# A change to a kernel

A Trainium2 kernel in raw Bass. Each change is traced through the code before it is run; then its result is given, and at the end why.

## The inputs

From the reference program:

~~~python
kernel_name = 'mk_sandwich_d1_jaxref_r8_3402b3'
~~~

The reference program's inputs, by name, type and shape:

~~~text
L0_attn_x: float32 [16, 512, 128]
L0_attn_W_xproj: float32 [129, 128]
L0_attn_dt_bias: float32 [1]
L0_attn_A_log: float32 [1]
L0_attn_D: float32 [1]
L0_ffn_wqkv: float32 [2, 128, 1536]
L0_ffn_q_scale: float32 [2, 64]
L0_ffn_k_scale: float32 [2, 64]
L0_ffn_wo: float32 [2, 512, 128]
L0_ffn_ln_g: float32 [2, 128]
L0_ffn_ln_b: float32 [2, 128]
L0_ffn_w1: float32 [2, 128, 682]
L0_ffn_b1: float32 [2, 682]
L0_ffn_w2: float32 [2, 341, 128]
L0_ffn_b2: float32 [2, 128]
~~~

## The kernel

This version passes the check below. Parts that the changes do not touch are left out, as marked.

~~~python
from contextlib import ExitStack
import numpy as np
import concourse.bass as bass
from concourse import mybir
F32 = mybir.dt.float32
BF16 = mybir.dt.bfloat16
ALU = mybir.AluOpType
ACT = mybir.ActivationFunctionType
AX = mybir.AxisListType
P = 128
D = 128
STATE = 64
HEADS, DH, WIN = 8, 64, 64
INNER = HEADS * DH
QK_SCALE = 8.0
NEG = -1.0e30
# ... lines 17 to 20 left out
def shape_constants(tokens):
    k = np.arange(P)
    ident = (k[:, None] == k[None, :]).astype(np.float32)
# ... lines 24 to 28 left out
    own = np.where(j <= i, 0.0, NEG)
    prev = np.where(j >= i, 0.0, NEG)
    first = np.concatenate([own, np.full_like(prev, NEG)], axis=1).astype(np.float32)
# ... lines 32 to 44 left out
    def rows(a):
        return a.reshape(tokens // P, P, 2 * DH).transpose(1, 0, 2).reshape(P, -1)
    return np.ascontiguousarray(
        np.concatenate([ident, upto, later, causal, first, left, right, rows(cosines), rows(sines)], axis=1).astype(np.float32))
def attention_steps(z, layer):
    steps = []
    for m in range(5):
# ... lines 52 to 54 left out
        if m > 0:
            steps += [(name, z, layer, m - 1) for name in ("turn_o", "o_evac", "wo", "wo_add")]
        if m < 4:
            steps += [(name, z, layer, (m, g)) for g in range(2) for name in ("turn_p", "p_evac")]
            steps += [(name, z, layer, m) for name in ("pv", "o_norm")]
    return steps
# ... lines 61 to 67 stand in the diff
    return s + [("down", z, layer, 0), ("resid", z, layer, 0)]
def qkv_steps(z, layer):
# ... lines 70 to 106 left out
def ssd_done(first, z, again):
    if first:
# ... lines 109 to 219 stand in the diff
    BLK = T // P
    DEPTH = wqkv.shape[0]
# ... lines 222 to 224 left out
    assert T == 512 and D == P and SEQS % 2 == 0 and PASSES >= 3
    ctx = ExitStack()
    with ctx:
        def sb(name, shape, dt=F32):
            return ctx.enter_context(nc.sbuf_tensor(name, shape, dt))
# ... lines 230 to 232 left out
        ident, upto, later = cst[:, 0:P], cst[:, P:2 * P], cst[:, 2 * P:3 * P]
# ... lines 234 to 240 left out
        wqkv_s = sb("wqkv_s", [D, DEPTH, 3 * INNER])
        wo_s = sb("wo_s", [P, DEPTH, INNER // P, D])
        w1_s = sb("w1_s", [D, DEPTH, 2 * HID])
        w2_s = sb("w2_s", [P, DEPTH, CHUNKS, D])
        b1_s = sb("b1_s", [P, DEPTH, 2, CHUNKS])
        b2_s = sb("b2_s", [P, DEPTH, D])
# ... lines 247 to 252 left out
        ones = sb("ones", [P, P])
        minus_half = sb("minus_half", [P, BLK])
# ... lines 255 to 268 stand in the diff
        gates = sb("gates", [P, 2, T])
        uT = sb("uT", [P, CHUNKS, T])
        stats = sb("stats", [P, 2, BLK, 6])
        mv = sb("mv", [P, 2, BLK, 2])
# ... lines 273 to 275 left out
        ss = sb("ss", [P, 2 * HEADS, 2])
        ssc = sb("ssc", [P, 2 * HEADS])
        ssl = sb("ssl", [P, 2 * HEADS])
        rnorm = sb("rnorm", [P, 2 * HEADS])
# ... lines 280 to 315 left out
        pM = ps("pM", [P, 2, 512])
        def semaphore(name):
            return ctx.enter_context(nc.semaphore(name))
# ... lines 319 to 325 left out
        s_gate = semaphore("s_gate")
# ... lines 327 to 331 left out
        s_ln_apply = semaphore("s_ln_apply")
# ... lines 333 to 345 left out
        s_resid = semaphore("s_resid")
# ... lines 347 to 358 left out
        s_ssd_proj = semaphore("s_ssd_proj")
# ... lines 360 to 366 stand in the diff
        s_turn_q = semaphore("s_turn_q")
# ... lines 368 to 379 stand in the diff
        s_xn_evac = semaphore("s_xn_evac")
# ... lines 381 to 384 left out
        s_hold = semaphore("s_hold")
# ... lines 386 to 405 left out
            def nth(self, name, k):
                if self.first:
                    return max(k, 0)
                per_pass = sum(s[0] == name for s in PASS)
                return self.section * per_pass + (STRIDE - per_pass + k)
            def so_far(self, name):
                return self.nth(name, sum(s[0] == name for s in self.listed[:self.at]))
            def rest(self, name):
                return STRIDE - sum(s[0] == name for s in self.listed)
# ... lines 415 to 419 left out
        def _(sp):
# ... lines 421 to 428 left out
            for n, src in enumerate((dt_bias, a_log, d_skip)):
                sp.dma_start(ssd_par[:, n:n + 1], src.partition_broadcast(P)).then_inc(s_tables, 16)
# ... lines 431 to 446 left out
            def section(count):
                for name, z, layer, arg, n in count.steps():
                    if name == "v_shift":
                        m = arg
                        sp.wait_ge(s_v_shift, 16 * count.nth("v_shift", n - 1))
                        sp.sem_inc(s_hold, 1)
                        sp.wait_ge(s_v_evac, count.nth("v_evac", n))
                        sp.dma_start(v_even[z][0:WIN, m, :, :], v_odd[z][0:WIN, m, :, :]).then_inc(s_v_shift, 16)
                    elif name == "v_next":
                        m = arg
                        sp.wait_ge(s_v_next, 16 * count.nth("v_next", n - 1))
                        sp.sem_inc(s_hold, 1)
                        sp.wait_ge(s_v_evac, count.so_far("v_evac"))
                        sp.dma_start(v_even[z][WIN:P, m + 1, :, :], v_odd[z][WIN:P, m, :, :]).then_inc(s_v_next, 16)
                    elif name == "load":
                        sp.wait_ge(s_x1_copy, count.so_far("x1_copy"))
                        sp.sem_inc(s_hold, 1)
                        if count.first:
# ... lines 465 to 470 stand in the diff
                        seq = 2 * count.section + (0 if z == 0 else 1 if n == 3 else -1)
                        sp.dma_start(out[seq].rearrange("(m p) d -> p m d", p=P),
                                            outb[z][:, :, :]).then_inc(s_stored[z], 16)
                if count.first:
                    sp.wait_ge(s_v_shift, 16 * count.so_far("v_shift"))
# ... lines 476 to 481 stand in the diff
                    sp.drain().then_inc(s_section, 1)
                    sp.wait_ge(s_section, 5)
                    sp.sem_inc(s_hold, 1)
# ... lines 485 to 495 left out
        def _(pe):
            mm, turn = nc.tensor.matmul, nc.tensor.transpose
            def section(count):
                for name, z, layer, arg, n in count.steps():
                    if name == "turn_x":
                        if count.first:
# ... lines 502 to 504 left out
                        if layer == 0:
                            pe.wait_ge(s_sn_apply, count.nth("sn_apply", ssd_done(count.first, z, n == 5)))
                            pe.wait_ge(s_pv, count.nth("pv", 12 if (n == 5 if count.first else z == 0) else 0))
                            src = xnew[z]
                        else:
                            pe.wait_ge(s_resid, count.nth("resid", 2 + z - count.first))
                            src = xres[z]
# ... lines 512 to 532 stand in the diff
                    elif name == "up_g":
# ... lines 534 to 537 left out
                        mm(pM[0:size, 0, :], w1_s[:, layer, lo:lo + size], hnT[:, :], start=True,
                           stop=True).then_inc(s_up_g, 1)
                    elif name == "up_a":
                        j = arg
                        pe.wait_ge(s_ln_affine, count.so_far("ln_affine"))
                        pe.wait_ge(s_gate, count.nth("gate", n - 1))
                        lo, size = P * j, SIZES[j]
                        mm(pM[0:size, 1, :], w1_s[:, layer, lo:lo + size], hnT[:, :], start=True,
                           stop=True).then_inc(s_up_a, 1)
                    elif name == "down":
                        pe.wait_ge(s_gate, count.so_far("gate"))
# ... lines 549 to 591 left out
                    elif name == "turn_xn":
                        pe.wait_ge(s_sn_apply, count.so_far("sn_apply"))
                        pe.wait_ge(s_wo_add, count.so_far("wo_add"))
# ... lines 595 to 630 left out
                    elif name == "scores":
# ... lines 632 to 637 left out
                        pe.sem_inc(s_hold, 1)
# ... lines 639 to 661 left out
                    elif name == "pv":
# ... lines 663 to 667 left out
                        pe.wait_ge(s_wo_add, count.so_far("wo_add"))
# ... lines 669 to 675 left out
                    elif name == "turn_o":
                        pe.wait_ge(s_o_norm, count.nth("o_norm", n))
                        pe.wait_ge(s_p_evac, count.so_far("p_evac"))
                        for c in range(4):
                            last = turn(pT[:, c * P:(c + 1) * P], o_rows[:, 2 * c:2 * c + 2, :], ident)
                        last.then_inc(s_turn_o, 1)
                    elif name == "wo":
                        pe.wait_ge(s_o_evac, count.nth("o_evac", n))
                        for c in range(4):
                            last = mm(pO[:, 0:D], oT[:, c, :], wo_s[:, layer, c, :], start=c == 0, stop=c == 3)
                        last.then_inc(s_wo, 1)
# ... lines 687 to 697 stand in the diff
                    pe.sem_inc(s_turn_q, count.rest("turn_q"))
# ... lines 699 to 712 left out
                    pe.sem_inc(s_hold, 1)
            pe.wait_ge(s_tables, N_TABLES)
            pe.wait_ge(s_setup, 2)
            turn(pM[:, 0, 0:P], wx_rows[:, :], ident).then_inc(s_wx, 1)
# ... lines 717 to 722 left out
        def _(act):
            activation = nc.scalar.activation
            def copy(out, in_):
                return activation(out, in_, ACT.Copy)
            def section(count):
                def link(ins):
                    ins.then_inc(s_act_chain, 1)
                    act.wait_ge(s_act_chain, count.next_link())
                gelu_loaded = True
                def exponentials():
                    nonlocal gelu_loaded
                    if gelu_loaded:
                        act.sem_inc(s_hold, 1)
                        nc.scalar.preload_act_table_set("natural_log_exp_and_others")
                    gelu_loaded = False
                for name, z, layer, arg, n in count.steps():
                    if name == "shift_lo":
                        act.wait_ge(s_turn_x, count.so_far("turn_x"))
# ... lines 741 to 749 stand in the diff
                                          scale=lng_s[:, layer:layer + 1]).then_inc(s_ln_affine, 1)
                    elif name == "gelu":
                        j = arg
                        act.wait_ge(s_up_g, count.nth("up_g", n))
                        act.wait_ge(s_gate, count.nth("gate", n - 2))
                        size = SIZES[j]
                        gelu_loaded = True
                        activation(gates[0:size, n % 2, :], pM[0:size, 0, :], ACT.Gelu,
# ... lines 758 to 779 left out
                    elif name == "v_evac":
                        m = arg
                        act.wait_ge(s_proj_v, count.nth("proj_v", n))
                        copy(v_odd[z][:, m, :, :],
                             pQ[:, m % 2, :].rearrange("p (h d) -> p h d", h=HEADS)).then_inc(s_v_evac, 1)
                    elif name == "xn_evac":
                        act.wait_ge(s_turn_xn, count.so_far("turn_xn"))
                        copy(xnT[:, :], pO[:, :]).then_inc(s_xn_evac, 1)
                    elif name == "bt_evac":
                        act.wait_ge(s_ssd_proj, count.so_far("ssd_proj"))
                        copy(BT[:, :], pS[0:STATE, 0, :]).then_inc(s_bt_evac, 1)
# ... lines 791 to 814 left out
                    elif name == "p_evac":
                        act.wait_ge(s_turn_p, count.nth("turn_p", n))
                        act.wait_ge(s_pv, count.nth("pv", (n - 1) // 2))
                        copy(probsT[:, (n - 1) % 2, :, :], pT[:, :].rearrange("p (h t) -> p h t", h=4)).then_inc(s_p_evac, 1)
                    elif name == "o_evac":
                        act.wait_ge(s_turn_o, count.nth("turn_o", n))
                        act.wait_ge(s_wo, count.nth("wo", n - 1))
                        copy(oT[:, :, :], pT[:, :].rearrange("p (c t) -> p c t", c=4)).then_inc(s_o_evac, 1)
                act.sem_inc(s_act_chain, CHAIN - count.links)
# ... lines 824 to 830 stand in the diff
                    act.sem_inc(s_rinv, count.rest("rinv"))
# ... lines 832 to 844 left out
                    act.sem_inc(s_hold, 1)
# ... lines 846 to 852 left out
        def _(dve):
            v = nc.vector
            def section(count):
# ... lines 856 to 863 stand in the diff
                        dve.wait_ge(s_proj, count.so_far("proj"))
# ... lines 865 to 884 stand in the diff
                            last = v.bn_aggr(mv[:, n % 2, m, :], stats[:, n % 2, m, :])
                        last.then_inc(s_ln_stats, 1)
                    elif name == "ln_apply":
                        kind = arg
# ... lines 889 to 898 stand in the diff
                            last = v.tensor_tensor(outb[z][:, :, :], x1[z][:, :, :], outb[z][:, :, :], ALU.add)
                        last.then_inc(s_ln_apply, 1)
                    elif name == "sn_stats":
                        kind = arg
                        dve.wait_ge(s_sn_apply, count.nth("sn_apply", n - 1))
                        if kind == "x":
                            dve.wait_ge(s_loaded[z], (1 + (n > 6) if count.first else count.section + 2) * 16)
                        if kind == "y":
                            dve.wait_ge(s_y_off, count.so_far("y_off"))
                        src = {"x": xin[z], "y": y, "1": xin[z]}[kind]
                        for m in range(BLK):
                            ins = v.bn_stats(sn_st[:, n % 2, m, :], src[:, m, :])
                        link(ins)
                        dve.sem_inc(s_hold, 1)
# ... lines 913 to 915 left out
                    elif name == "gate":
# ... lines 917 to 920 left out
                        v.scalar_tensor_tensor(uT[0:size, j, :], pM[0:size, 1, :], b1_s[0:size, layer, 0, j:j + 1],
                                                      gates[0:size, n % 2, :], ALU.add, ALU.mult).then_inc(s_gate, 1)
                    elif name == "resid":
                        dve.wait_ge(s_down, count.so_far("down"))
                        dve.wait_ge(s_resid_bias, count.so_far("resid_bias"))
                        v.tensor_tensor(xres[z][:, :, :], pM[:, 0, :].rearrange("p (m d) -> p m d", m=BLK),
                                               xb[:, :, :], ALU.add).then_inc(s_resid, 1)
# ... lines 928 to 1001 left out
                    elif name == "wo_add":
                        m = arg
                        dve.wait_ge(s_wo, count.so_far("wo"))
                        before = xres[z]
                        if layer == 0:
                            dve.wait_ge(s_ln_apply, count.nth("ln_apply", 0 if count.first else 2 * z))
                            before = xnew[z]
                        v.tensor_tensor(xres[z][:, m, :], before[:, m, :], pO[:, 0:D], ALU.add).then_inc(s_wo_add, 1)
                dve.sem_inc(s_dve_chain, CHAIN - count.links)
# ... lines 1011 to 1017 stand in the diff
                    dve.sem_inc(s_gate, count.rest("gate"))
                    dve.sem_inc(s_resid, count.rest("resid"))
# ... lines 1020 to 1029 left out
                    dve.sem_inc(s_wo_add, count.rest("wo_add"))
                    dve.drain().then_inc(s_section, 1)
                    dve.wait_ge(s_section, 5)
                    dve.sem_inc(s_hold, 1)
            for z in range(2):
# ... lines 1035 to 1041 stand in the diff
            dve.wait_ge(s_tables, N_TABLES)
            v.tensor_copy(ident_h[:, :], ident)
# ... lines 1044 to 1058 left out
            v.tensor_copy(wx_tok[:, 1:1 + STATE], pM[:, 0, 0:STATE]).then_inc(s_wx, 1)
# ... lines 1060 to 1065 left out
        def _(pool):
            g = nc.gpsimd
            def section(count):
                def link(ins):
                    ins.then_inc(s_pool_chain, 1)
                    pool.wait_ge(s_pool_chain, count.next_link())
                for name, z, layer, arg, n in count.steps():
                    if name == "ln_rstd":
                        kind = arg
                        pool.wait_ge(s_ln_stats, count.nth("ln_stats", n))
                        pool.sem_inc(s_hold, 1)
# ... lines 1077 to 1079 left out
                    elif name == "sn_apply":
                        kind = arg
# ... lines 1082 to 1084 left out
                        if kind == "1":
                            pool.wait_ge(s_wo_add, count.so_far("wo_add"))
                        pool.sem_inc(s_hold, 1)
                        link(g.tensor_scalar(sn_veps[:, n % 2, :], sn_mv[:, n % 2, :, 1], LN_EPS, None, ALU.add))
                        link(g.tensor_tensor(sn_r[:, n % 2, :], sn_veps[:, n % 2, :], minus_half[:, 0:BLK], ALU.pow))
                        pool.sem_inc(s_hold, 1)
                        src = {"x": xin[z], "y": y, "1": xin[z]}[kind]
                        dst = {"x": xn, "y": y, "1": xnew[z]}[kind]
# ... lines 1093 to 1099 left out
                    elif name == "x1_copy":
                        pool.wait_ge(s_sn_apply, count.nth("sn_apply", ssd_done(count.first, z, n == 3)))
                        pool.wait_ge(s_ln_apply, count.so_far("ln_apply"))
                        pool.sem_inc(s_hold, 1)
                        g.tensor_copy(x1[z][:, :, :], xin[z][:, :, :]).then_inc(s_x1_copy, 1)
                    elif name == "resid_bias":
                        pool.wait_ge(s_wo_add, count.nth("wo_add", 4 * (n - 1 + count.first)))
                        pool.wait_ge(s_resid, count.so_far("resid"))
# ... lines 1108 to 1125 left out
                if count.first:
# ... lines 1127 to 1130 left out
                    pool.sem_inc(s_resid_bias, count.rest("resid_bias"))
# ... lines 1132 to 1135 left out
                    pool.sem_inc(s_hold, 1)
# ... lines 1137 to 1161 left out
~~~

## The check

Each version is built for the chip and then run in the instruction-level simulator with its race detector on. The run must end, and the outputs must be finite and agree with the reference within bounds. A version can fail by a data race, a semaphore race, a deadlock, NaN or inf, wrong values, a read of memory that it has not written, or a refusal by the build. The simulator fills memory that was never written with NaN and refuses most reads of bytes that still belong to an earlier tile.

## Change 1, to the kernel above

~~~diff
--- before.py
+++ after.py
@@ -61,7 +61,7 @@
 def ln_steps(z, layer, kind):
     return [(n, z, layer, kind) for n in ("ln_stats", "ln_rstd", "ln_apply")]
 def mlp_steps(z, layer):
-    s = [(n, z, layer, 0) for n in ("x_turn", "x_lo", "x_hi", "resid_bias", "turn_h")]
+    s = [(n, z, layer, 0) for n in ("h_shift", "resid_bias")]
     s += ln_steps(z, layer, "h")
     s += [(n, z, layer, 0) for n in ("turn_hn", "ln_affine")]
     s += [(n, z, layer, j) for j in range(CHUNKS) for n in ("up_g", "gelu", "up_a", "gate")]
@@ -109,111 +109,109 @@
         return 9 if again else 3 * (z + 1)
     return 0 if z else 3
 ORDER = [
-    0, 394, 1, 395, 396, 286, 397, 2, 398, 401, 5, 288, 3, 399, 287, 4, 290, 405, 402, 291, 11, 6, 292, 406, 7,
-    413, 407, 409, 8, 9, 12, 293, 403, 294, 14, 414, 417, 10, 13, 295, 15, 415, 408, 296, 16, 298, 418, 17, 20,
-    400, 404, 423, 297, 18, 21, 419, 299, 410, 411, 26, 22, 425, 23, 27, 421, 422, 19, 300, 416, 24, 29, 120,
-    28, 30, 431, 429, 302, 430, 25, 301, 31, 303, 41, 32, 289, 433, 426, 304, 432, 420, 434, 35, 427, 435, 437,
-    436, 42, 33, 36, 438, 37, 38, 34, 441, 439, 39, 442, 306, 305, 44, 449, 40, 43, 307, 46, 451, 443, 45, 308,
-    445, 60, 47, 450, 309, 310, 50, 452, 61, 446, 51, 453, 454, 63, 455, 440, 457, 52, 458, 48, 49, 53, 459, 54,
-    461, 55, 62, 64, 56, 462, 71, 463, 447, 57, 456, 65, 465, 72, 74, 66, 311, 58, 73, 67, 59, 316, 468, 460,
-    466, 68, 312, 318, 469, 470, 467, 317, 69, 471, 75, 320, 474, 70, 321, 412, 472, 76, 77, 475, 473, 86, 87,
-    80, 89, 81, 88, 82, 319, 78, 322, 323, 83, 324, 79, 424, 84, 325, 326, 328, 85, 428, 91, 90, 101, 327, 329,
-    330, 332, 92, 331, 95, 96, 334, 333, 335, 336, 97, 93, 102, 337, 98, 444, 338, 94, 99, 104, 339, 103, 100,
-    448, 476, 106, 105, 478, 464, 477, 479, 483, 107, 480, 110, 484, 108, 111, 481, 121, 112, 487, 485, 113,
-    488, 109, 489, 114, 115, 495, 490, 116, 496, 497, 117, 482, 499, 118, 119, 486, 122, 491, 500, 343, 340,
-    123, 492, 124, 498, 501, 342, 503, 505, 341, 127, 125, 504, 128, 344, 493, 126, 513, 507, 129, 511, 345,
-    131, 514, 130, 512, 346, 502, 515, 347, 516, 517, 519, 508, 520, 132, 509, 348, 349, 506, 518, 523, 521,
-    350, 352, 133, 524, 134, 531, 351, 525, 533, 135, 532, 534, 535, 536, 353, 354, 355, 539, 522, 136, 137,
-    540, 537, 138, 494, 358, 314, 541, 143, 359, 527, 356, 144, 538, 543, 528, 145, 357, 544, 146, 147, 545,
-    360, 139, 529, 550, 552, 148, 542, 547, 361, 149, 548, 154, 551, 155, 150, 362, 549, 553, 151, 554, 156,
-    157, 158, 152, 363, 526, 169, 555, 153, 159, 140, 558, 160, 556, 163, 170, 559, 164, 557, 560, 141, 561,
-    562, 165, 565, 510, 161, 166, 172, 563, 566, 162, 171, 142, 569, 570, 167, 567, 571, 173, 577, 168, 578,
-    564, 581, 174, 582, 579, 546, 184, 568, 580, 573, 574, 175, 583, 178, 585, 179, 315, 185, 203, 586, 584,
-    180, 176, 575, 181, 593, 177, 182, 186, 594, 587, 595, 597, 589, 183, 189, 596, 187, 598, 190, 599, 601,
-    193, 590, 191, 192, 602, 605, 188, 603, 194, 606, 591, 607, 195, 613, 204, 615, 196, 530, 197, 614, 198,
-    616, 617, 618, 600, 199, 621, 619, 200, 201, 202, 609, 364, 622, 623, 205, 604, 366, 610, 620, 611, 365,
-    627, 206, 625, 368, 369, 629, 207, 624, 626, 630, 634, 208, 210, 211, 370, 632, 633, 636, 209, 212, 214,
-    631, 371, 637, 635, 640, 213, 372, 373, 638, 641, 215, 642, 639, 216, 217, 643, 374, 367, 644, 375, 647,
-    376, 645, 218, 651, 378, 576, 377, 648, 219, 220, 380, 653, 379, 221, 381, 382, 649, 226, 652, 227, 383,
-    655, 646, 384, 229, 385, 650, 656, 592, 228, 659, 660, 222, 663, 657, 230, 661, 386, 664, 612, 231, 572,
-    232, 665, 237, 588, 238, 233, 662, 240, 234, 239, 667, 668, 241, 235, 387, 677, 675, 608, 676, 678, 236,
-    242, 252, 669, 671, 243, 313, 679, 680, 223, 246, 666, 683, 224, 247, 248, 628, 253, 684, 681, 244, 249,
-    672, 687, 255, 245, 685, 254, 688, 250, 695, 251, 682, 388, 673, 256, 689, 697, 257, 686, 267, 696, 268,
-    258, 261, 270, 699, 698, 262, 703, 263, 225, 700, 704, 259, 701, 658, 260, 691, 264, 265, 269, 705, 271,
-    266, 272, 273, 707, 654, 389, 702, 708, 674, 692, 276, 277, 390, 693, 670, 709, 690, 274, 278, 279, 706,
-    275, 711, 714, 716, 712, 280, 713, 717, 392, 710, 281, 715, 393, 694, 718, 282, 283, 720, 284, 391, 285,
-    719, 721,
+    0, 382, 1, 383, 384, 286, 385, 2, 386, 389, 5, 3, 387, 4, 393, 390, 288, 11, 6, 289, 394, 7, 401, 395, 397,
+    8, 9, 12, 290, 391, 291, 14, 402, 405, 10, 13, 292, 15, 403, 396, 293, 16, 295, 406, 17, 20, 388, 392, 411,
+    294, 18, 21, 407, 296, 398, 399, 26, 22, 413, 23, 27, 409, 410, 19, 297, 404, 24, 29, 120, 28, 30, 419, 417,
+    299, 418, 25, 298, 31, 300, 41, 32, 287, 421, 414, 301, 420, 408, 422, 35, 415, 423, 425, 424, 42, 33, 36,
+    426, 37, 38, 34, 429, 427, 39, 430, 303, 302, 44, 437, 40, 43, 304, 46, 439, 431, 45, 305, 433, 60, 47, 438,
+    306, 307, 50, 440, 61, 434, 51, 441, 442, 63, 443, 428, 445, 52, 446, 48, 49, 53, 447, 54, 449, 55, 62, 64,
+    56, 450, 71, 451, 435, 57, 444, 65, 453, 72, 74, 66, 308, 58, 73, 67, 59, 313, 456, 448, 454, 68, 309, 457,
+    458, 455, 69, 459, 75, 462, 70, 315, 400, 460, 76, 77, 463, 461, 86, 87, 80, 89, 81, 88, 82, 314, 78, 316,
+    317, 83, 318, 79, 412, 84, 319, 320, 322, 85, 416, 91, 90, 101, 321, 323, 324, 326, 92, 325, 95, 96, 328,
+    327, 329, 330, 97, 93, 102, 331, 98, 432, 332, 94, 99, 104, 333, 103, 100, 436, 464, 106, 105, 466, 452,
+    465, 467, 471, 107, 468, 110, 472, 108, 111, 469, 121, 112, 475, 473, 113, 476, 109, 477, 114, 115, 483,
+    478, 116, 484, 485, 117, 470, 487, 118, 119, 474, 122, 479, 488, 335, 334, 123, 480, 124, 486, 489, 491,
+    493, 127, 125, 492, 128, 481, 126, 501, 495, 129, 499, 336, 131, 502, 130, 500, 337, 490, 503, 338, 504,
+    505, 507, 496, 508, 132, 497, 339, 340, 494, 506, 511, 509, 341, 343, 133, 512, 134, 519, 342, 513, 521,
+    135, 520, 522, 523, 524, 344, 345, 346, 527, 510, 136, 137, 528, 525, 138, 482, 349, 311, 529, 143, 350,
+    515, 347, 144, 526, 531, 516, 145, 348, 532, 146, 147, 533, 351, 139, 517, 538, 540, 148, 530, 535, 352,
+    149, 536, 154, 539, 155, 150, 353, 537, 541, 151, 542, 156, 157, 158, 152, 354, 514, 169, 543, 153, 159,
+    140, 546, 160, 544, 163, 170, 547, 164, 545, 548, 141, 549, 550, 165, 553, 498, 161, 166, 172, 551, 554,
+    162, 171, 142, 557, 558, 167, 555, 559, 173, 565, 168, 566, 552, 569, 174, 570, 567, 534, 184, 556, 568,
+    561, 562, 175, 571, 178, 573, 179, 312, 185, 203, 574, 572, 180, 176, 563, 181, 581, 177, 182, 186, 582,
+    575, 583, 585, 577, 183, 189, 584, 187, 586, 190, 587, 589, 193, 578, 191, 192, 590, 593, 188, 591, 194,
+    594, 579, 595, 195, 601, 204, 603, 196, 518, 197, 602, 198, 604, 605, 606, 588, 199, 609, 607, 200, 201,
+    202, 597, 355, 610, 611, 205, 592, 598, 608, 599, 615, 206, 613, 357, 617, 207, 612, 614, 618, 622, 208,
+    210, 211, 358, 620, 621, 624, 209, 212, 214, 619, 359, 625, 623, 628, 213, 360, 361, 626, 629, 215, 630,
+    627, 216, 217, 631, 362, 356, 632, 363, 635, 364, 633, 218, 639, 366, 564, 365, 636, 219, 220, 368, 641,
+    367, 221, 369, 370, 637, 226, 640, 227, 371, 643, 634, 372, 229, 373, 638, 644, 580, 228, 647, 648, 222,
+    651, 645, 230, 649, 374, 652, 600, 231, 560, 232, 653, 237, 576, 238, 233, 650, 240, 234, 239, 655, 656,
+    241, 235, 375, 665, 663, 596, 664, 666, 236, 242, 252, 657, 659, 243, 310, 667, 668, 223, 246, 654, 671,
+    224, 247, 248, 616, 253, 672, 669, 244, 249, 660, 675, 255, 245, 673, 254, 676, 250, 683, 251, 670, 376,
+    661, 256, 677, 685, 257, 674, 267, 684, 268, 258, 261, 270, 687, 686, 262, 691, 263, 225, 688, 692, 259,
+    689, 646, 260, 679, 264, 265, 269, 693, 271, 266, 272, 273, 695, 642, 377, 690, 696, 662, 680, 276, 277,
+    378, 681, 658, 697, 678, 274, 278, 279, 694, 275, 699, 702, 704, 700, 280, 701, 705, 380, 698, 281, 703,
+    381, 682, 706, 282, 283, 708, 284, 379, 285, 707, 709,
 ]
 FIRST_ORDER = [
-    0, 1, 2, 3, 4, 7, 8, 5, 6, 11, 9, 10, 12, 13, 14, 15, 16, 17, 18, 19, 20, 21, 22, 414, 415, 23, 416, 417,
-    421, 418, 419, 422, 425, 24, 420, 426, 427, 429, 25, 433, 428, 423, 437, 434, 424, 435, 430, 332, 26, 436,
-    438, 439, 27, 29, 30, 31, 441, 28, 432, 442, 34, 449, 32, 431, 443, 33, 450, 451, 445, 453, 35, 452, 454,
-    455, 457, 461, 36, 446, 458, 37, 440, 38, 459, 447, 462, 469, 471, 463, 470, 472, 473, 456, 333, 465, 474,
-    39, 40, 477, 475, 41, 466, 460, 478, 42, 479, 46, 467, 47, 481, 448, 48, 476, 43, 482, 480, 49, 50, 51, 483,
-    468, 485, 44, 52, 57, 488, 489, 58, 444, 59, 486, 490, 53, 492, 54, 464, 60, 484, 45, 55, 493, 56, 491, 496,
-    498, 61, 497, 487, 62, 494, 495, 499, 500, 503, 501, 72, 502, 507, 504, 63, 66, 508, 505, 67, 514, 509, 73,
-    506, 515, 519, 516, 511, 68, 517, 64, 520, 74, 512, 521, 75, 523, 513, 69, 65, 70, 518, 71, 524, 76, 531,
-    533, 532, 525, 522, 77, 78, 527, 534, 87, 535, 81, 539, 88, 536, 82, 537, 79, 528, 89, 540, 510, 83, 543,
-    90, 529, 84, 80, 541, 85, 545, 544, 91, 551, 553, 552, 86, 106, 107, 554, 109, 92, 555, 547, 538, 93, 96,
-    556, 559, 97, 98, 526, 560, 542, 557, 99, 94, 558, 108, 95, 110, 561, 530, 100, 563, 101, 102, 548, 549,
-    565, 117, 103, 111, 118, 567, 562, 568, 564, 112, 104, 105, 546, 113, 570, 119, 336, 114, 571, 572, 337,
-    120, 115, 550, 338, 116, 340, 573, 574, 341, 121, 122, 132, 123, 342, 126, 166, 133, 575, 569, 124, 127,
-    134, 128, 343, 576, 125, 129, 344, 345, 135, 130, 339, 131, 346, 577, 136, 347, 348, 566, 349, 137, 147,
-    350, 352, 138, 141, 351, 353, 142, 354, 356, 143, 355, 167, 148, 150, 144, 357, 139, 140, 358, 149, 359,
-    145, 151, 578, 146, 580, 152, 579, 581, 153, 582, 156, 583, 585, 157, 584, 154, 158, 586, 155, 159, 589,
-    590, 160, 587, 161, 597, 591, 162, 601, 163, 164, 165, 598, 168, 599, 602, 593, 360, 588, 169, 603, 594,
-    170, 600, 362, 605, 361, 173, 364, 607, 606, 595, 174, 175, 613, 615, 614, 592, 609, 616, 365, 617, 176,
-    618, 172, 608, 366, 621, 604, 367, 619, 610, 363, 171, 620, 178, 368, 622, 177, 369, 625, 179, 623, 611,
-    180, 626, 370, 372, 633, 371, 624, 634, 181, 637, 635, 627, 374, 182, 183, 373, 638, 636, 641, 639, 375,
-    642, 184, 378, 189, 643, 376, 334, 190, 379, 645, 629, 191, 640, 192, 644, 377, 647, 380, 646, 193, 630,
-    652, 194, 631, 649, 654, 335, 381, 185, 200, 201, 650, 195, 651, 653, 196, 655, 197, 186, 203, 202, 628,
-    656, 382, 383, 657, 198, 660, 204, 215, 661, 199, 205, 658, 206, 662, 663, 216, 659, 209, 664, 667, 187,
-    210, 665, 211, 668, 669, 666, 207, 596, 208, 218, 212, 217, 671, 188, 672, 673, 213, 612, 679, 219, 214,
-    680, 648, 681, 683, 220, 675, 670, 676, 230, 684, 685, 221, 677, 224, 689, 674, 222, 225, 687, 226, 688,
-    231, 227, 632, 223, 249, 695, 682, 691, 228, 696, 229, 697, 232, 686, 698, 699, 233, 700, 235, 703, 701,
-    236, 239, 692, 693, 704, 678, 237, 238, 250, 707, 234, 240, 705, 708, 241, 717, 242, 709, 715, 694, 716,
-    243, 702, 719, 718, 723, 720, 724, 244, 245, 246, 706, 721, 725, 722, 711, 247, 248, 384, 385, 729, 251,
-    714, 727, 386, 712, 252, 713, 388, 253, 389, 728, 734, 255, 726, 731, 732, 256, 735, 254, 257, 390, 736,
-    738, 733, 737, 391, 260, 258, 259, 739, 740, 392, 742, 741, 393, 261, 743, 744, 745, 262, 394, 749, 263,
-    746, 395, 747, 750, 396, 264, 398, 397, 265, 753, 266, 399, 755, 754, 748, 400, 267, 402, 272, 401, 751,
-    403, 404, 273, 757, 761, 765, 762, 275, 405, 274, 276, 406, 268, 277, 283, 760, 758, 690, 710, 766, 387,
-    763, 278, 279, 767, 769, 752, 764, 759, 284, 768, 280, 407, 281, 286, 285, 770, 779, 282, 777, 287, 288,
-    771, 269, 408, 778, 298, 780, 289, 781, 299, 782, 292, 293, 783, 785, 773, 301, 730, 294, 786, 295, 290,
-    291, 300, 787, 789, 790, 774, 296, 775, 409, 776, 799, 297, 270, 797, 303, 302, 304, 313, 307, 798, 791,
-    800, 314, 308, 784, 316, 801, 805, 802, 309, 806, 305, 793, 803, 310, 306, 315, 807, 311, 317, 312, 271,
-    811, 318, 809, 788, 794, 319, 410, 804, 808, 322, 795, 756, 810, 320, 321, 323, 324, 816, 325, 772, 817,
-    326, 792, 818, 412, 796, 813, 814, 327, 819, 815, 413, 812, 328, 329, 820, 411, 822, 823, 330, 821, 331,
+    0, 1, 2, 3, 4, 7, 8, 5, 6, 11, 9, 10, 12, 13, 14, 15, 16, 17, 18, 19, 20, 21, 22, 405, 406, 23, 407, 408,
+    412, 409, 410, 413, 416, 24, 411, 417, 418, 420, 25, 424, 419, 414, 428, 425, 415, 426, 421, 332, 26, 427,
+    429, 430, 27, 29, 30, 31, 432, 28, 423, 433, 34, 440, 32, 422, 434, 33, 441, 442, 436, 444, 35, 443, 445,
+    446, 448, 452, 36, 437, 449, 37, 431, 38, 450, 438, 453, 460, 462, 454, 461, 463, 464, 447, 333, 456, 465,
+    39, 40, 468, 466, 41, 457, 451, 469, 42, 470, 46, 458, 47, 472, 439, 48, 467, 43, 473, 471, 49, 50, 51, 474,
+    459, 476, 44, 52, 57, 479, 480, 58, 435, 59, 477, 481, 53, 483, 54, 455, 60, 475, 45, 55, 484, 56, 482, 487,
+    489, 61, 488, 478, 62, 485, 486, 490, 491, 494, 492, 72, 493, 498, 495, 63, 66, 499, 496, 67, 505, 500, 73,
+    497, 506, 510, 507, 502, 68, 508, 64, 511, 74, 503, 512, 75, 514, 504, 69, 65, 70, 509, 71, 515, 76, 522,
+    524, 523, 516, 513, 77, 78, 518, 525, 87, 526, 81, 530, 88, 527, 82, 528, 79, 519, 89, 531, 501, 83, 534,
+    90, 520, 84, 80, 532, 85, 536, 535, 91, 542, 544, 543, 86, 106, 107, 545, 109, 92, 546, 538, 529, 93, 96,
+    547, 550, 97, 98, 517, 551, 533, 548, 99, 94, 549, 108, 95, 110, 552, 521, 100, 554, 101, 102, 539, 540,
+    556, 117, 103, 111, 118, 558, 553, 559, 555, 112, 104, 105, 537, 113, 561, 119, 336, 114, 562, 563, 120,
+    115, 541, 116, 564, 565, 338, 121, 122, 132, 123, 339, 126, 166, 133, 566, 560, 124, 127, 134, 128, 340,
+    567, 125, 129, 341, 342, 135, 130, 337, 131, 343, 568, 136, 344, 345, 557, 346, 137, 147, 347, 349, 138,
+    141, 348, 350, 142, 351, 353, 143, 352, 167, 148, 150, 144, 354, 139, 140, 355, 149, 356, 145, 151, 569,
+    146, 571, 152, 570, 572, 153, 573, 156, 574, 576, 157, 575, 154, 158, 577, 155, 159, 580, 581, 160, 578,
+    161, 588, 582, 162, 592, 163, 164, 165, 589, 168, 590, 593, 584, 357, 579, 169, 594, 585, 170, 591, 596,
+    173, 598, 597, 586, 174, 175, 604, 606, 605, 583, 600, 607, 359, 608, 176, 609, 172, 599, 360, 612, 595,
+    361, 610, 601, 358, 171, 611, 178, 362, 613, 177, 363, 616, 179, 614, 602, 180, 617, 364, 366, 624, 365,
+    615, 625, 181, 628, 626, 618, 368, 182, 183, 367, 629, 627, 632, 630, 369, 633, 184, 372, 189, 634, 370,
+    334, 190, 373, 636, 620, 191, 631, 192, 635, 371, 638, 374, 637, 193, 621, 643, 194, 622, 640, 645, 335,
+    375, 185, 200, 201, 641, 195, 642, 644, 196, 646, 197, 186, 203, 202, 619, 647, 376, 377, 648, 198, 651,
+    204, 215, 652, 199, 205, 649, 206, 653, 654, 216, 650, 209, 655, 658, 187, 210, 656, 211, 659, 660, 657,
+    207, 587, 208, 218, 212, 217, 662, 188, 663, 664, 213, 603, 670, 219, 214, 671, 639, 672, 674, 220, 666,
+    661, 667, 230, 675, 676, 221, 668, 224, 680, 665, 222, 225, 678, 226, 679, 231, 227, 623, 223, 249, 686,
+    673, 682, 228, 687, 229, 688, 232, 677, 689, 690, 233, 691, 235, 694, 692, 236, 239, 683, 684, 695, 669,
+    237, 238, 250, 698, 234, 240, 696, 699, 241, 708, 242, 700, 706, 685, 707, 243, 693, 710, 709, 714, 711,
+    715, 244, 245, 246, 697, 712, 716, 713, 702, 247, 248, 378, 720, 251, 705, 718, 703, 252, 704, 253, 380,
+    719, 725, 255, 717, 722, 723, 256, 726, 254, 257, 381, 727, 729, 724, 728, 382, 260, 258, 259, 730, 731,
+    383, 733, 732, 384, 261, 734, 735, 736, 262, 385, 740, 263, 737, 386, 738, 741, 387, 264, 389, 388, 265,
+    744, 266, 390, 746, 745, 739, 391, 267, 393, 272, 392, 742, 394, 395, 273, 748, 752, 756, 753, 275, 396,
+    274, 276, 397, 268, 277, 283, 751, 749, 681, 701, 757, 379, 754, 278, 279, 758, 760, 743, 755, 750, 284,
+    759, 280, 398, 281, 286, 285, 761, 770, 282, 768, 287, 288, 762, 269, 399, 769, 298, 771, 289, 772, 299,
+    773, 292, 293, 774, 776, 764, 301, 721, 294, 777, 295, 290, 291, 300, 778, 780, 781, 765, 296, 766, 400,
+    767, 790, 297, 270, 788, 303, 302, 304, 313, 307, 789, 782, 791, 314, 308, 775, 316, 792, 796, 793, 309,
+    797, 305, 784, 794, 310, 306, 315, 798, 311, 317, 312, 271, 802, 318, 800, 779, 785, 319, 401, 795, 799,
+    322, 786, 747, 801, 320, 321, 323, 324, 807, 325, 763, 808, 326, 783, 809, 403, 787, 804, 805, 327, 810,
+    806, 404, 803, 328, 329, 811, 402, 813, 814, 330, 812, 331,
 ]
 FINAL_ORDER = [
-    240, 0, 241, 373, 374, 242, 1, 375, 2, 376, 244, 377, 3, 4, 5, 245, 378, 246, 6, 380, 247, 11, 12, 379, 384,
-    7, 248, 385, 8, 381, 249, 392, 9, 382, 383, 14, 10, 13, 16, 386, 15, 250, 17, 26, 393, 20, 396, 388, 251,
-    21, 394, 389, 395, 397, 27, 28, 402, 390, 22, 398, 18, 404, 29, 23, 252, 30, 19, 400, 401, 24, 25, 408, 391,
-    410, 31, 32, 41, 409, 399, 412, 411, 413, 253, 416, 254, 256, 42, 255, 44, 405, 414, 243, 406, 35, 420, 36,
-    421, 33, 258, 37, 257, 417, 34, 259, 418, 260, 261, 43, 262, 428, 422, 38, 45, 429, 263, 39, 40, 60, 432,
-    430, 46, 431, 415, 424, 61, 63, 47, 264, 433, 436, 50, 437, 51, 419, 434, 387, 48, 438, 62, 425, 52, 426,
-    49, 64, 53, 440, 71, 442, 441, 54, 403, 449, 447, 423, 55, 56, 57, 65, 72, 448, 444, 58, 435, 407, 265, 73,
-    59, 66, 269, 450, 67, 439, 271, 270, 74, 445, 68, 75, 69, 273, 70, 451, 76, 446, 274, 77, 266, 86, 87, 452,
-    275, 78, 79, 80, 276, 81, 453, 82, 88, 277, 83, 267, 443, 89, 84, 278, 427, 454, 279, 90, 281, 101, 85, 91,
-    280, 92, 282, 283, 284, 102, 285, 95, 272, 268, 287, 96, 288, 286, 289, 97, 290, 93, 98, 291, 94, 292, 99,
-    455, 100, 106, 103, 104, 456, 457, 107, 458, 105, 108, 459, 109, 110, 462, 111, 112, 460, 463, 466, 113,
-    468, 114, 467, 464, 474, 461, 115, 465, 478, 470, 475, 476, 479, 116, 117, 471, 477, 118, 480, 482, 483,
-    484, 119, 490, 481, 472, 492, 293, 295, 491, 494, 294, 297, 493, 298, 495, 120, 121, 498, 496, 473, 123,
-    486, 122, 299, 502, 497, 125, 499, 487, 488, 126, 300, 301, 503, 489, 500, 510, 501, 504, 302, 124, 303,
-    512, 511, 506, 304, 127, 514, 305, 306, 513, 518, 469, 307, 515, 519, 507, 131, 516, 520, 132, 308, 522,
-    508, 311, 524, 523, 312, 309, 128, 531, 310, 526, 517, 521, 133, 529, 134, 532, 313, 527, 135, 485, 129,
-    530, 314, 315, 130, 505, 528, 533, 296, 316, 146, 534, 136, 137, 537, 539, 535, 538, 140, 147, 540, 536,
-    138, 544, 541, 141, 142, 542, 139, 545, 548, 143, 543, 549, 144, 148, 556, 149, 150, 509, 546, 550, 145,
-    151, 557, 560, 525, 152, 547, 155, 552, 558, 561, 555, 559, 156, 562, 157, 161, 553, 158, 162, 564, 153,
-    565, 154, 566, 554, 572, 163, 573, 574, 568, 159, 576, 571, 575, 577, 164, 580, 160, 165, 166, 578, 563,
-    569, 167, 581, 570, 180, 181, 170, 579, 171, 168, 183, 584, 585, 172, 173, 182, 582, 592, 594, 583, 593,
-    169, 595, 174, 596, 586, 591, 184, 175, 597, 588, 176, 589, 191, 590, 192, 600, 177, 185, 601, 598, 186,
-    551, 599, 602, 178, 604, 179, 317, 606, 193, 605, 608, 318, 187, 609, 613, 319, 188, 611, 189, 603, 321,
-    194, 190, 612, 614, 195, 610, 196, 206, 322, 197, 323, 200, 207, 567, 324, 201, 209, 208, 198, 202, 617,
-    615, 199, 325, 587, 203, 326, 204, 618, 210, 616, 327, 205, 329, 328, 211, 221, 212, 330, 607, 320, 331,
-    332, 213, 335, 222, 224, 215, 333, 216, 217, 214, 218, 336, 334, 337, 219, 338, 223, 339, 220, 225, 340,
-    226, 227, 230, 228, 229, 341, 231, 232, 342, 233, 234, 235, 236, 237, 343, 238, 239, 345, 347, 346, 349,
-    344, 348, 350, 351, 352, 353, 354, 355, 356, 357, 359, 360, 358, 361, 363, 362, 365, 364, 366, 367, 368,
-    369, 370, 371, 372,
+    240, 0, 358, 359, 1, 360, 2, 361, 362, 3, 4, 5, 242, 363, 243, 6, 365, 244, 11, 12, 364, 369, 7, 245, 370,
+    8, 366, 246, 377, 9, 367, 368, 14, 10, 13, 16, 371, 15, 247, 17, 26, 378, 20, 381, 373, 248, 21, 379, 374,
+    380, 382, 27, 28, 387, 375, 22, 383, 18, 389, 29, 23, 249, 30, 19, 385, 386, 24, 25, 393, 376, 395, 31, 32,
+    41, 394, 384, 397, 396, 398, 250, 401, 251, 253, 42, 252, 44, 390, 399, 241, 391, 35, 405, 36, 406, 33, 255,
+    37, 254, 402, 34, 256, 403, 257, 258, 43, 259, 413, 407, 38, 45, 414, 260, 39, 40, 60, 417, 415, 46, 416,
+    400, 409, 61, 63, 47, 261, 418, 421, 50, 422, 51, 404, 419, 372, 48, 423, 62, 410, 52, 411, 49, 64, 53, 425,
+    71, 427, 426, 54, 388, 434, 432, 408, 55, 56, 57, 65, 72, 433, 429, 58, 420, 392, 262, 73, 59, 66, 266, 435,
+    67, 424, 74, 430, 68, 75, 69, 70, 436, 76, 431, 268, 77, 263, 86, 87, 437, 269, 78, 79, 80, 270, 81, 438,
+    82, 88, 271, 83, 264, 428, 89, 84, 272, 412, 439, 273, 90, 275, 101, 85, 91, 274, 92, 276, 277, 278, 102,
+    279, 95, 267, 265, 281, 96, 282, 280, 283, 97, 284, 93, 98, 285, 94, 286, 99, 440, 100, 106, 103, 104, 441,
+    442, 107, 443, 105, 108, 444, 109, 110, 447, 111, 112, 445, 448, 451, 113, 453, 114, 452, 449, 459, 446,
+    115, 450, 463, 455, 460, 461, 464, 116, 117, 456, 462, 118, 465, 467, 468, 469, 119, 475, 466, 457, 477,
+    287, 476, 479, 478, 289, 480, 120, 121, 483, 481, 458, 123, 471, 122, 290, 487, 482, 125, 484, 472, 473,
+    126, 291, 292, 488, 474, 485, 495, 486, 489, 293, 124, 294, 497, 496, 491, 295, 127, 499, 296, 297, 498,
+    503, 454, 298, 500, 504, 492, 131, 501, 505, 132, 299, 507, 493, 302, 509, 508, 303, 300, 128, 516, 301,
+    511, 502, 506, 133, 514, 134, 517, 304, 512, 135, 470, 129, 515, 305, 306, 130, 490, 513, 518, 288, 307,
+    146, 519, 136, 137, 522, 524, 520, 523, 140, 147, 525, 521, 138, 529, 526, 141, 142, 527, 139, 530, 533,
+    143, 528, 534, 144, 148, 541, 149, 150, 494, 531, 535, 145, 151, 542, 545, 510, 152, 532, 155, 537, 543,
+    546, 540, 544, 156, 547, 157, 161, 538, 158, 162, 549, 153, 550, 154, 551, 539, 557, 163, 558, 559, 553,
+    159, 561, 556, 560, 562, 164, 565, 160, 165, 166, 563, 548, 554, 167, 566, 555, 180, 181, 170, 564, 171,
+    168, 183, 569, 570, 172, 173, 182, 567, 577, 579, 568, 578, 169, 580, 174, 581, 571, 576, 184, 175, 582,
+    573, 176, 574, 191, 575, 192, 585, 177, 185, 586, 583, 186, 536, 584, 587, 178, 589, 179, 308, 591, 193,
+    590, 593, 187, 594, 598, 188, 596, 189, 588, 194, 190, 597, 599, 195, 595, 196, 206, 310, 197, 311, 200,
+    207, 552, 312, 201, 209, 208, 198, 202, 602, 600, 199, 313, 572, 203, 314, 204, 603, 210, 601, 315, 205,
+    317, 316, 211, 221, 212, 318, 592, 309, 319, 320, 213, 323, 222, 224, 215, 321, 216, 217, 214, 218, 324,
+    322, 325, 219, 326, 223, 327, 220, 225, 328, 226, 227, 230, 228, 229, 329, 231, 232, 330, 233, 234, 235,
+    236, 237, 331, 238, 239, 333, 332, 334, 335, 336, 337, 338, 339, 340, 341, 342, 344, 345, 343, 346, 348,
+    347, 350, 349, 351, 352, 353, 354, 355, 356, 357,
 ]
 def build(nc, x, w_xproj, dt_bias, a_log, d_skip, wqkv, q_scale, k_scale, wo, ln_g, ln_b, w1, b1, w2, b2, const, out):
     SEQS, T, _ = x.shape
@@ -255,14 +253,15 @@
         xin = [sb(f"xin{z}", [P, BLK, D]) for z in range(2)]
         x1 = [sb(f"x1{z}", [P, BLK, D]) for z in range(2)]
         xnew = [sb(f"xnew{z}", [P, BLK, D]) for z in range(2)]
-        xres = [sb(f"xres{z}", [P, BLK, D]) for z in range(2)]
+        rows = [sb(f"rows{z}", [P, 2 * BLK * D]) for z in range(2)]
+        xres = [r[:, 0:BLK * D].rearrange("p (m d) -> p m d", m=BLK) for r in rows]
+        moved = [r[:, BLK * D:2 * BLK * D].rearrange("p (m d) -> p m d", m=BLK) for r in rows]
         outb = [sb(f"outb{z}", [P, BLK, D]) for z in range(2)]
         qT = [sb(f"qT{z}", [P, HEADS // 2, T]) for z in range(2)]
         kT = [sb(f"kT{z}", [P, HEADS // 2, WIN + T]) for z in range(2)]
         v_odd = [sb(f"v_odd{z}", [P, BLK, HEADS, DH]) for z in range(2)]
         v_even = [sb(f"v_even{z}", [P, BLK, HEADS, DH]) for z in range(2)]
         hT = sb("hT", [P, T])
-        hM = sb("hM", [P, T])
         hn = sb("hn", [P, BLK, D])
         hnT = sb("hnT", [P, T])
         xb = sb("xb", [P, BLK, D])
@@ -360,7 +359,6 @@
         s_ssd_seg = semaphore("s_ssd_seg")
         s_ssd_y = semaphore("s_ssd_y")
         s_tok_evac = semaphore("s_tok_evac")
-        s_turn_h = semaphore("s_turn_h")
         s_turn_hn = semaphore("s_turn_hn")
         s_turn_k = semaphore("s_turn_k")
         s_turn_p = semaphore("s_turn_p")
@@ -368,12 +366,10 @@
         s_turn_x = semaphore("s_turn_x")
         s_up_a = semaphore("s_up_a")
         s_up_g = semaphore("s_up_g")
-        s_x_turn = semaphore("s_x_turn")
-        s_x_lo = semaphore("s_x_lo")
-        s_x_hi = semaphore("s_x_hi")
         s_turn_xn = semaphore("s_turn_xn")
         s_v_evac = semaphore("s_v_evac")
         s_v_next = semaphore("s_v_next")
+        s_h_shift = semaphore("s_h_shift")
         s_v_shift = semaphore("s_v_shift")
         s_wo = semaphore("s_wo")
         s_wo_add = semaphore("s_wo_add")
@@ -465,6 +461,12 @@
                             load(z, n + 1)
                         else:
                             load(z, (2 * count.section + (4 if z == 0 else 3)) % SEQS)
+                    elif name == "h_shift":
+                        sp.wait_ge(s_h_shift, 32 * count.nth("h_shift", n - 1))
+                        sp.sem_inc(s_hold, 1)
+                        sp.wait_ge(s_wo_add, count.nth("wo_add", 4 * (n - 1 + count.first)))
+                        sp.dma_start(moved[z][1:P, :, :], xres[z][0:P - 1, :, :]).then_inc(s_h_shift, 16)
+                        sp.dma_start(moved[z][0:1, 1:BLK, :], xres[z][P - 1:P, 0:BLK - 1, :]).then_inc(s_h_shift, 16)
                     elif name == "store":
                         sp.wait_ge(s_ln_apply, count.so_far("ln_apply"))
                         sp.sem_inc(s_hold, 1)
@@ -476,6 +478,9 @@
                     sp.sem_inc(s_hold, 1)
                     sp.wait_ge(s_v_next, 16 * count.so_far("v_next"))
                     sp.sem_inc(s_hold, 1)
+                    sp.wait_ge(s_h_shift, 32 * count.so_far("h_shift"))
+                    sp.sem_inc(s_hold, 1)
+                    sp.sem_inc(s_h_shift, 32 * count.rest("h_shift"))
                     sp.sem_inc(s_v_shift, 16 * count.rest("v_shift"))
                     sp.sem_inc(s_v_next, 16 * count.rest("v_next"))
                     sp.drain()
@@ -512,21 +517,9 @@
                         for m in range(BLK):
                             last = turn(pQ[:, 0, m * P:(m + 1) * P], src[:, m, :], ident)
                         last.then_inc(s_turn_x, 1)
-                    elif name == "x_turn":
-                        pe.wait_ge(s_wo_add, count.nth("wo_add", 4 * (n - 1 + count.first)))
-                        pe.wait_ge(s_resid, count.so_far("resid"))
-                        for m in range(BLK):
-                            last = turn(pM[:, 0, m * P:(m + 1) * P], xres[z][:, m, :], ident)
-                        last.then_inc(s_x_turn, 1)
-                    elif name == "turn_h":
-                        pe.wait_ge(s_x_lo, count.so_far("x_lo"))
-                        pe.wait_ge(s_x_hi, count.so_far("x_hi"))
-                        pe.wait_ge(s_gate, count.so_far("gate"))
-                        for m in range(BLK):
-                            last = turn(pM[:, 1, m * P:(m + 1) * P], hM[:, m * P:(m + 1) * P], ident)
-                        last.then_inc(s_turn_h, 1)
                     elif name == "turn_hn":
                         pe.wait_ge(s_ln_apply, count.so_far("ln_apply"))
+                        pe.wait_ge(s_resid, count.so_far("resid"))
                         for m in range(BLK):
                             last = turn(pM[:, 0, m * P:(m + 1) * P], hn[:, m, :], ident)
                         last.then_inc(s_turn_hn, 1)
@@ -687,11 +680,9 @@
                 if count.first:
                     pe.drain()
                     pe.sem_inc(s_turn_x, count.rest("turn_x"))
-                    pe.sem_inc(s_turn_h, count.rest("turn_h"))
                     pe.sem_inc(s_turn_hn, count.rest("turn_hn"))
                     pe.sem_inc(s_up_g, count.rest("up_g"))
                     pe.sem_inc(s_up_a, count.rest("up_a"))
-                    pe.sem_inc(s_x_turn, count.rest("x_turn"))
                     pe.sem_inc(s_down, count.rest("down"))
                     pe.sem_inc(s_proj, count.rest("proj"))
                     pe.sem_inc(s_proj_v, count.rest("proj_v"))
@@ -741,9 +732,6 @@
                         act.wait_ge(s_proj, count.so_far("proj"))
                         act.wait_ge(s_proj_v, count.so_far("proj_v"))
                         copy(hT[0:D // 2, :], pQ[0:D // 2, 0, :]).then_inc(s_shift_lo, 1)
-                    elif name == "x_lo":
-                        act.wait_ge(s_x_turn, count.so_far("x_turn"))
-                        copy(hM[0:D // 2, :], pM[0:D // 2, 0, :]).then_inc(s_x_lo, 1)
                     elif name == "ln_affine":
                         act.wait_ge(s_turn_hn, count.so_far("turn_hn"))
                         activation(hnT[:, :], pM[:, 0, :], ACT.Identity, bias=lnb_s[:, layer:layer + 1],
@@ -824,7 +812,6 @@
                 if count.first:
                     act.drain()
                     act.sem_inc(s_shift_lo, count.rest("shift_lo"))
-                    act.sem_inc(s_x_lo, count.rest("x_lo"))
                     act.sem_inc(s_ln_affine, count.rest("ln_affine"))
                     act.sem_inc(s_gelu, count.rest("gelu"))
                     act.sem_inc(s_square, count.rest("square"))
@@ -856,8 +843,11 @@
                 def link(ins):
                     ins.then_inc(s_dve_chain, 1)
                     dve.wait_ge(s_dve_chain, count.next_link())
-                def halves(a):
-                    return a.rearrange("p (a h f) -> p a h f", a=2, h=HEADS)
+                def token_rows(z, kind, m):
+                    if kind == "o":
+                        return xres[z][:, m, :]
+                    own = rows[z][:, m * D:m * D + D // 2]
+                    return bass.AP(own.tensor, own.offset, [own.ap[0], [BLK * D + D // 2, 2], own.ap[1]])
                 for name, z, layer, arg, n in count.steps():
                     if name == "shift_hi":
                         dve.wait_ge(s_turn_x, count.so_far("turn_x"))
@@ -865,20 +855,15 @@
                         dve.wait_ge(s_proj_v, count.so_far("proj_v"))
                         v.tensor_copy(hT[D // 2:D, 1:T],
                                       pQ[D // 2:D, 0, 0:T - 1]).then_inc(s_shift_hi, 1)
-                    elif name == "x_hi":
-                        dve.wait_ge(s_x_turn, count.so_far("x_turn"))
-                        v.tensor_copy(hM[D // 2:D, 1:T],
-                                      pM[D // 2:D, 0, 0:T - 1]).then_inc(s_x_hi, 1)
                     elif name == "ln_stats":
                         kind = arg
                         dve.wait_ge(s_ln_apply, count.nth("ln_apply", n - 2))
                         if kind == "h":
-                            dve.wait_ge(s_turn_h, count.so_far("turn_h"))
+                            dve.wait_ge(s_h_shift, 32 * count.so_far("h_shift"))
                         if kind == "o":
                             dve.wait_ge(s_resid, count.so_far("resid"))
-                        src = {"h": pM[:, 1, :].rearrange("p (m d) -> p m d", m=BLK), "o": xres[z]}[kind]
-                        for m in range(BLK):
-                            ins = v.bn_stats(stats[:, n % 2, m, :], src[:, m, :])
+                        for m in range(BLK):
+                            ins = v.bn_stats(stats[:, n % 2, m, :], token_rows(z, kind, m))
                         link(ins)
                         dve.sem_inc(s_hold, 1)
                         for m in range(BLK):
@@ -889,10 +874,10 @@
                         dve.wait_ge(s_ln_rstd, count.nth("ln_rstd", n))
                         if kind == "o" and not count.first:
                             dve.wait_ge(s_stored[z], (count.section + (n == 8)) * 16)
-                        src = {"h": pM[:, 1, :].rearrange("p (m d) -> p m d", m=BLK), "o": xres[z]}[kind]
                         dst = {"h": hn, "o": outb[z]}[kind]
                         for m in range(BLK):
-                            last = v.tensor_scalar(dst[:, m, :], src[:, m, :], mv[:, n % 2, m, 0:1],
+                            to = dst[:, m, :].rearrange("p (k f) -> p k f", k=2) if kind == "h" else dst[:, m, :]
+                            last = v.tensor_scalar(to, token_rows(z, kind, m), mv[:, n % 2, m, 0:1],
                                                    rstd[:, n % 2, m:m + 1], ALU.subtract, ALU.mult)
                         if kind == "o":
                             link(last)
@@ -1011,7 +996,6 @@
                 if count.first:
                     dve.drain()
                     dve.sem_inc(s_shift_hi, count.rest("shift_hi"))
-                    dve.sem_inc(s_x_hi, count.rest("x_hi"))
                     dve.sem_inc(s_ln_stats, count.rest("ln_stats"))
                     dve.sem_inc(s_ln_apply, count.rest("ln_apply"))
                     dve.sem_inc(s_sn_stats, count.rest("sn_stats"))
@@ -1035,7 +1019,8 @@
                 v.memset(kT[z][:, :, 0:WIN], 0.0)
                 v.memset(v_even[z][WIN:P, 0, :, :], 0.0)
             v.memset(hT[D // 2:D, 0:1], 0.0)
-            v.memset(hM[D // 2:D, 0:1], 0.0)
+            for z in range(2):
+                v.memset(moved[z][0:1, 0, :], 0.0)
             v.memset(ss[:, :, 1:2], 1e-24)
             v.memset(ones[:, :], 1.0)
             v.memset(minus_half[:, :], -0.5).then_inc(s_setup, 1)
~~~

### Trace

1. The hunks, in order.
- `mlp_steps`: five steps become `h_shift`, `resid_bias`.
- The three order tables are renumbered.
- `xres` becomes a view of columns 0:512 of a new `rows[z]` ([P, 1024] F32). `moved` is a view of columns 512:1024. `hM` goes.
- `s_turn_h`, `s_x_turn`, `s_x_lo`, `s_x_hi` go; `s_h_shift` comes.
- SP gains the `h_shift` branch (two DMAs) and a wait plus top-up at the end of the first section.
- PE loses `x_turn` and `turn_h`; `turn_hn` gains a wait on `s_resid`.
- ACT loses `x_lo`. DVE loses `x_hi` and the helper `halves`, and gains `token_rows`.
- `ln_stats` and `ln_apply` read SBUF instead of `pM` bank 1. The memset of `hM` becomes memsets of `moved[z][0:1, 0, :]`.

2. Index arithmetic of the shift. The old code kept features 0:64 of each token and moved features 64:128 on by one token.
The first DMA puts `xres[p-1, m]` into `moved[p, m]` for p = 1..127. The second puts `xres[127, m-1]` into `moved[0, m]` for m = 1..3. Token 0 takes the memset zero.
`token_rows` for "h" starts at column 128m with a step of 512+64 = 576, count 2, then 64 unit steps.
m=0: columns 0..63 and 576..639, which is `moved[:, 0, 64:128]`. m=3: 384..447 and 960..1023, the last column of the row.
So the operand stays in its partition row and only dim 0 steps partitions, as the Trainium skill's SBUF page requires. Values equal the old ones.

3. Operand legality. Both DMAs keep partitions in dim 0: 127 partitions by 512 contiguous floats, and one partition by 3×128. Neither needs a cast. Source and destination columns of `rows[z]` are disjoint.
`ln_apply` writes `hn` through "p (k f) -> p k f", k=2, shape [P,2,64], matching its input; both are SBUF with legal scalars.
`bn_stats` now gets [P,2,64] for a six-number output. If all 128 elements count as one stream, mean and variance do not depend on the split. The Trainium skill does not say how `bn_stats` treats two free dims; this remains a small risk.

4. Are bytes of `moved` written before the first read? DMA one covers partitions 1..127 fully, DMA two covers partition 0 for m=1..3, and the memset covers partition 0 for m=0. The memsets precede `v.memset(minus_half...).then_inc(s_setup, 1)` on DVE. PE waits `pe.wait_ge(s_setup, 2)` before its setup turn, whose `s_wx` begins the setup exchange back to DVE. Later `ln_stats` is reached through `wo` on PE, `wo_add` on DVE and `h_shift` on SP, so the zero has landed by then. Closed.

5. Semaphore values. Each `h_shift` adds 32. SP waits `32 * count.nth("h_shift", n - 1)` before the next pair, and `ln_stats` waits for 32·n.
The DMA page warns of two DMAs in flight sharing one semaphore. Here the awaited value is the full sum of both and no later pair is in flight, so an intermediate value never passes.
First section, three MLPs: 32, 64, 96. SP then adds 32·(STRIDE−3) to the 96, giving 32·STRIDE. In section 1, `nth` gives STRIDE+k, so waits are 32·(STRIDE+k). Consistent. The top-up follows SP's `store` wait on `s_ln_apply`, which DVE's waits on `s_h_shift` in that section precede, so no DVE wait can be met early by it.

6. Read order on `xres`. `h_shift` waits for `wo_add` 4·(n−1+first), the very value the removed `x_turn` used. First section: 4, 8, 12. A later section with n=2 waits four past the base.
Who overwrites `xres[z]` next? `resid`, which waits `s_down`, after `gate`, `up_g`, `ln_affine`, `turn_hn`, `ln_apply`, `ln_stats`, and its wait on `s_h_shift`. Closed for both DMAs.

7. May `h_shift` overwrite `moved[z]` while an earlier LN still reads it? For layer 1, `turn_x` waits for `resid`, which follows `turn_hn` and thus the old `ln_apply`; attention then leads to `wo_add`. For layer 0 of a new sequence, `wo_add` waits `count.nth("ln_apply", 0 if count.first else 2 * z)`. With z=1 the second `ln_apply` of a section is the "o" of the carried-over MLP; with z=0 all of the previous section counts. That "o" follows `resid`, hence the "h" reads. Closed.

8. PSUM. Bank 0: `turn_hn` now makes the first write of an MLP. It waits `s_resid`, so the former reader of `down`'s output is done; the gelu reads precede `down`. Bank 1: only `up_a` and `gate` remain in print, with `s_gate` n−1 between trips.
`hn` reuse: the old chain through `turn_h` is gone. DVE passes the gates of MLP n−1, each behind `up_a`, `ln_affine`, `turn_hn`, before `ln_apply` of MLP n. In ORDER, indices 296, 300, 304 stand ahead of 317. Closed.

9. Order tables and deadlock. An MLP now has 2+3+2+12+2 = 21 steps if CHUNKS is 3, which fits the numbering. ORDER drops 12 indices (four MLPs), FIRST_ORDER nine, FINAL_ORDER fifteen.
ORDER's `h_shift` entries are 286, 313, 334, 355, each at the old `x_turn` place, and their `ln_stats` 288, 315, 336, 357 come later. FIRST_ORDER: 336, 357, 378 before 338, 359, 380. FINAL_ORDER: 240, 266, 287, 308, 333 before 242, 268, 289, 310, 335.
The producers `x_turn` waited on already preceded that position, so SP blocking there waits only for earlier entries. In ORDER 335 stands before 334, but that is `resid_bias` on Pool and does not use the shift. In FINAL_ORDER 333 precedes `store` 332 on SP; nothing printed in that shift needs that store. No cycle.

10. Removed names. No printed line still uses `hM`, `halves` or the four removed semaphores. DVE lines 928 to 1001 are left out and cannot show whether `halves` is called there. Space: `hM` gives back 2 KiB and `rows` adds 4 KiB, net 2 KiB per partition; the total cannot be formed.

11. Weighing. No printed race, count or order fault stands. The riskiest new access is the DMA write of `moved[z]` against earlier DVE reads, closed by `wo_add`'s wait on `s_ln_apply` and by the `resid` chain. What remains is the builder's view of `bn_stats` over two free dims, and the unseen lines. The forecast is a pass.

Verdict before the run: it passes the check (chance of passing: 80 in 100).

### Result

The version passed the check.

## Why change 1 passed

A near version deadlocked:

~~~text
DeadlockException: Deadlock detected!
simulate(): machine quiescent with 9 timeline(s) still parked — deadlock:
  Core 0: DVE waits for SP, SP waits for DVE.
  The program has branches, so an instruction said to be still to come may never run.
  Core 0: DVE is stuck at I-11243 (BNStats, kernel.py:868): s_h_shift (Sem154) is 2848 and must be >= 2880. SP I-652 (DMACopy, kernel.py:470) would add 16, but SP is stuck at it; 7 more instructions would add to it.
[cut]
~~~

From that version to this one:

~~~diff
--- before.py
+++ after.py
@@ -466,6 +466,4 @@
                         sp.sem_inc(s_hold, 1)
                         sp.wait_ge(s_wo_add, count.nth("wo_add", 4 * (n - 1 + count.first)))
-                        sp.sem_inc(s_hold, 1)
-                        sp.wait_ge(s_ln_apply, count.so_far("ln_apply"))
                         sp.dma_start(moved[z][1:P, :, :], xres[z][0:P - 1, :, :]).then_inc(s_h_shift, 16)
                         sp.dma_start(moved[z][0:1, 1:BLK, :], xres[z][P - 1:P, 0:BLK - 1, :]).then_inc(s_h_shift, 16)
~~~

The easiest break was the DMA overwriting `moved[z]` and reading `xres[z]` too early, or waiting for too much.

Beside its wait on `s_h_shift`, the shift keeps only `sp.wait_ge(s_wo_add, count.nth("wo_add", 4 * (n - 1 + count.first)))`. That orders its source. Old reads of `moved[z]` are covered too: layer 0's `wo_add` waits on `s_ln_apply`, and layer 1's `turn_x` on `s_resid`, which follows the normalisation.

The near version added `sp.wait_ge(s_ln_apply, count.so_far("ln_apply"))`. Its message has 2848 = 32·89 against 2880 = 32·90. I-652 and 7 more adders make 8 copies, four shifts, which fits the second of `FINAL_ORDER`'s five.

There the shift is 266, its `ln_stats` 268, and 263 is the "o" `ln_apply` of the MLP begun at 240. The list runs 266, 268, 263. Likely `so_far` counts in program order (its `at` is set in omitted lines), so 263 is included. DVE then stops at 268 for the shift, while SP waits for 263 behind it. In `ORDER`, 309 precedes 315, so the loop survives.

The deciding rule, from code and message: a wait before a shift must not need DVE work queued behind that shift's consumer.

On a chip. No chip run of this version is shown, and a pass in the simulator leaves that open.

The trace in hindsight. The forecast was right. Step 7 decided it, with step 6: the `wo_add` and `resid` chains already order the shift, so no `ln_apply` wait is needed. Step 9 found the order tables free of a cycle, and the run bears that out.



The pass settles, for the simulator, the doubt in step 3 about `bn_stats` over two free dims, and the doubts in step 10 about `halves` in omitted lines and about space. Step 9 guessed CHUNKS as 3; the index gaps agree with it. The trace did not examine whether `so_far` follows program order or the printed schedule, which the near failure turns on.

To carry over. When a step moves to another engine's queue, check that its waits cover the real readers and writers of its buffers, and that none counts work which the schedule places behind the step's own consumer.
